# Placement of the tensor engine's waits in the first trips of the expert pipeline

A Trainium2 kernel in raw Bass, reviewed for correctness before it was run.

## The reference

~~~python
import numpy as np
import jax
import jax.numpy as jnp
def _softmax(x, axis=-1):
    return jax.nn.softmax(x, axis=axis)
def _gelu(x):
    return jax.nn.gelu(x, approximate=True)
def _silu(x):
    return jax.nn.silu(x)
def _sigmoid(x):
    return jax.nn.sigmoid(x)
def _layernorm(x, axis=-1, eps=1e-05):
    m = jnp.mean(x, axis=axis, keepdims=True)
    v = jnp.var(x, axis=axis, keepdims=True)
    return (x - m) / jnp.sqrt(v + eps)
def _scatter_add(tgt, idx, src, axis=0):
    return tgt.at[idx].add(src)
def _segment_sum(src, seg, n):
    return jax.ops.segment_sum(src, seg, n)
kernel_name = 'mk_gps_d1_gnn_r8_7035f7'
def setup_inputs(seed: int=0):
    np.random.seed(seed)
    _w = jnp.asarray
    def _rec_inputs():
        import jax
        import jax.numpy as jnp
        _gk = jax.random.key(seed)
        x = 1.271e-05 + 0.05 * jax.random.normal(jax.random.fold_in(_gk, 1), (6250, 256), jnp.float32)
        src = jax.random.randint(jax.random.fold_in(_gk, 2), (100000,), 0, 6250, jnp.int32)
        dst = jax.random.randint(jax.random.fold_in(_gk, 3), (100000,), 0, 6250, jnp.int32)
        _o = jnp.argsort(dst, stable=True)
        src = src[_o]
        dst = dst[_o]
        edge_type_8 = jax.random.randint(jax.random.fold_in(_gk, 12), (100000,), 0, 8, jnp.int32)
        return (x, src, dst, edge_type_8)
    x, src, dst, edge_type_8 = _rec_inputs()
    def _L0_gnn_setup():
        import jax, jax.numpy as jnp
        import numpy as np
        N_NODES = 6250
        N_EDGES = 100000
        N_REL = 8
        HID = 256
        N_BASES = 30
        N_LAYERS = 2
        key = jax.random.key(seed)
        ks = jax.random.split(key, 6)
        edge_index = jax.random.randint(ks[0], (2, N_EDGES), 0, N_NODES)
        edge_type = jax.random.randint(ks[1], (N_EDGES,), 0, N_REL)
        s_w = (6.0 / (HID + HID)) ** 0.5
        emb = jax.random.normal(ks[2], (N_NODES, HID), dtype=jnp.float32) * 0.05
        bases = jax.random.uniform(ks[3], (N_LAYERS, N_BASES, HID, HID), dtype=jnp.float32, minval=-s_w, maxval=s_w)
        coeffs = jax.random.uniform(ks[4], (N_LAYERS, N_REL, N_BASES), dtype=jnp.float32, minval=-0.4, maxval=0.4)
        self_loops = jax.random.uniform(ks[5], (N_LAYERS, HID, HID), dtype=jnp.float32, minval=-s_w, maxval=s_w)
        return {'edge_index': edge_index, 'edge_type': edge_type, 'num_nodes': N_NODES, 'emb': emb, 'bases': bases, 'coeffs': coeffs, 'self_loops': self_loops}
    _L0_gnn_all = _L0_gnn_setup()
    _L0_gnn_in = {k: v for k, v in _L0_gnn_all.items() if k in ('bases', 'coeffs', 'self_loops')}
    del _L0_gnn_all
    def _L0_mix_setup():
        import jax, jax.numpy as jnp
        import numpy as np
        D_MODEL = 256
        NUM_HEADS = 8
        DEPTH = D_MODEL // NUM_HEADS
        B, L = (32, 512)
        def _feature_map(x):
            return jax.nn.elu(x) + 1.0
        key = jax.random.key(seed)
        ks = jax.random.split(key, 9)
        sc = 1.0 / np.sqrt(D_MODEL)
        return {'x': jax.random.normal(ks[0], (B, L, D_MODEL), dtype=jnp.float32), 'wq': jax.random.normal(ks[1], (D_MODEL, D_MODEL), dtype=jnp.float32) * sc, 'bq': jnp.zeros((D_MODEL,), dtype=jnp.float32), 'wk': jax.random.normal(ks[2], (D_MODEL, D_MODEL), dtype=jnp.float32) * sc, 'bk': jnp.zeros((D_MODEL,), dtype=jnp.float32), 'wv': jax.random.normal(ks[3], (D_MODEL, D_MODEL), dtype=jnp.float32) * sc, 'bv': jnp.zeros((D_MODEL,), dtype=jnp.float32), 'wo': jax.random.normal(ks[4], (D_MODEL, D_MODEL), dtype=jnp.float32) * sc, 'bo': jnp.zeros((D_MODEL,), dtype=jnp.float32)}
    _L0_mix_all = _L0_mix_setup()
    _L0_mix_in = {k: v for k, v in _L0_mix_all.items() if k in ('wq', 'bq', 'wk', 'bk', 'wv', 'bv', 'wo', 'bo')}
    del _L0_mix_all
    def _L0_ffn_setup():
        import jax, jax.numpy as jnp
        import numpy as np
        B, K, D = (512, 16, 256)
        E = 32
        H = int(D * 0.25)
        key = jax.random.key(seed)
        ks = jax.random.split(key, 7)
        d_rs = D ** (-0.5)
        h_rs = H ** (-0.5)
        x = jax.random.normal(ks[0], (B, K, D), dtype=jnp.float32)
        router_w = jax.random.uniform(ks[1], (E, D), jnp.float32, -d_rs, d_rs)
        router_b = jax.random.uniform(ks[2], (E,), jnp.float32, -d_rs, d_rs)
        W1 = jax.random.uniform(ks[3], (E, D, H), jnp.float32, -h_rs, h_rs)
        b1 = jax.random.uniform(ks[4], (E, H), jnp.float32, -h_rs, h_rs)
        W2 = jax.random.uniform(ks[5], (E, H, D), jnp.float32, -d_rs, d_rs)
        b2 = jax.random.uniform(ks[6], (E, D), jnp.float32, -d_rs, d_rs)
        return {'x': x, 'router_w': router_w, 'router_b': router_b, 'W1': W1, 'b1': b1, 'W2': W2, 'b2': b2}
    _L0_ffn_all = _L0_ffn_setup()
    _L0_ffn_in = {k: v for k, v in _L0_ffn_all.items() if k in ('router_w', 'router_b', 'W1', 'b1', 'W2', 'b2')}
    del _L0_ffn_all
    return {'x': x, 'src': src, 'dst': dst, 'edge_type_8': edge_type_8, 'L0_gnn_bases': _L0_gnn_in['bases'], 'L0_gnn_coeffs': _L0_gnn_in['coeffs'], 'L0_gnn_self_loops': _L0_gnn_in['self_loops'], 'L0_mix_wq': _L0_mix_in['wq'], 'L0_mix_bq': _L0_mix_in['bq'], 'L0_mix_wk': _L0_mix_in['wk'], 'L0_mix_bk': _L0_mix_in['bk'], 'L0_mix_wv': _L0_mix_in['wv'], 'L0_mix_bv': _L0_mix_in['bv'], 'L0_mix_wo': _L0_mix_in['wo'], 'L0_mix_bo': _L0_mix_in['bo'], 'L0_ffn_router_w': _L0_ffn_in['router_w'], 'L0_ffn_router_b': _L0_ffn_in['router_b'], 'L0_ffn_W1': _L0_ffn_in['W1'], 'L0_ffn_b1': _L0_ffn_in['b1'], 'L0_ffn_W2': _L0_ffn_in['W2'], 'L0_ffn_b2': _L0_ffn_in['b2']}
def reference(x, src, dst, edge_type_8, L0_gnn_bases, L0_gnn_coeffs, L0_gnn_self_loops, L0_mix_wq, L0_mix_bq, L0_mix_wk, L0_mix_bk, L0_mix_wv, L0_mix_bv, L0_mix_wo, L0_mix_bo, L0_ffn_router_w, L0_ffn_router_b, L0_ffn_W1, L0_ffn_b1, L0_ffn_W2, L0_ffn_b2):
    import jax
    import jax.numpy as jnp
    def _L0_gnn_ref(edge_index, edge_type, num_nodes, emb, bases, coeffs, self_loops):
        import jax, jax.numpy as jnp
        import numpy as np
        N_NODES = 6250
        N_EDGES = 100000
        N_REL = 8
        HID = 256
        N_BASES = 30
        N_LAYERS = 2
        src, dst = (edge_index[0], edge_index[1])
        deg = jax.ops.segment_sum(jnp.ones_like(dst, dtype=emb.dtype), dst, num_segments=num_nodes)
        deg_inv = 1.0 / jnp.maximum(deg, 1.0)
        x = emb
        n_layers = bases.shape[0]
        for l in range(n_layers):
            W = jnp.einsum('rb,bio->rio', coeffs[l], bases[l])
            h = jnp.einsum('ni,rio->rno', x, W)
            msg = h[edge_type, src] * deg_inv[dst][:, None]
            agg = jax.ops.segment_sum(msg, dst, num_segments=num_nodes)
            x_new = agg + x @ self_loops[l]
            if l < n_layers - 1:
                x_new = jax.nn.relu(x_new)
            x = x_new
        return x
    def _L0_mix_ref(x, wq, bq, wk, bk, wv, bv, wo, bo):
        import jax, jax.numpy as jnp
        import numpy as np
        D_MODEL = 256
        NUM_HEADS = 8
        DEPTH = D_MODEL // NUM_HEADS
        B, L = (32, 512)
        def _feature_map(x):
            return jax.nn.elu(x) + 1.0
        b, l, _ = x.shape
        q = (x @ wq + bq).reshape(b, l, NUM_HEADS, DEPTH)
        k = (x @ wk + bk).reshape(b, l, NUM_HEADS, DEPTH)
        v = (x @ wv + bv).reshape(b, l, NUM_HEADS, DEPTH)
        q = _feature_map(q)
        k = _feature_map(k)
        kv = jnp.einsum('blhd,blhe->bhde', k, v)
        k_sum = jnp.sum(k, axis=1)
        qkv = jnp.einsum('blhd,bhde->blhe', q, kv)
        normalizer = jnp.einsum('blhd,bhd->blh', q, k_sum) + 1e-06
        out = qkv / normalizer[..., None]
        out = out.reshape(b, l, D_MODEL)
        return out @ wo + bo
    def _L0_ffn_ref(x, router_w, router_b, W1, b1, W2, b2):
        import jax, jax.numpy as jnp
        import numpy as np
        B, K, D = (512, 16, 256)
        E = 32
        H = int(D * 0.25)
        xf = x.reshape(-1, D)
        logits = xf @ router_w.T + router_b
        idx = jnp.argmax(logits, axis=-1)
        w1t = jnp.take(W1, idx, axis=0)
        h = jnp.einsum('nd,ndh->nh', xf, w1t) + jnp.take(b1, idx, axis=0)
        h = jax.nn.relu(h)
        w2t = jnp.take(W2, idx, axis=0)
        out = jnp.einsum('nh,nhd->nd', h, w2t) + jnp.take(b2, idx, axis=0)
        out = jax.nn.relu(out)
        return out.reshape(x.shape)
    edge_index = jnp.stack([src, dst])
    xn = _layernorm(x, axis=-1)
    x = x + _L0_gnn_ref(edge_index, edge_type_8, 6250, xn, L0_gnn_bases, L0_gnn_coeffs, L0_gnn_self_loops) + _L0_mix_ref(xn[None], L0_mix_wq, L0_mix_bq, L0_mix_wk, L0_mix_bk, L0_mix_wv, L0_mix_bv, L0_mix_wo, L0_mix_bo)[0]
    x = x + _L0_ffn_ref(_layernorm(x, axis=-1)[None], L0_ffn_router_w, L0_ffn_router_b, L0_ffn_W1, L0_ffn_b1, L0_ffn_W2, L0_ffn_b2)[0]
    return x
_drawn_inputs = setup_inputs
def setup_inputs(seed=0):
    import zlib
    import numpy as np
    out = dict(_drawn_inputs(seed))
    spreads = {'L0_mix_bq': (0.0, 0.8),
     'L0_mix_bk': (0.0, 0.8),
     'L0_mix_bv': (0.0, 0.1),
     'L0_mix_bo': (0.0, 0.1)}
    factors = {'L0_mix_wq': 3.311, 'L0_ffn_b1': 4.27}
    for name, (base, spread) in spreads.items():
        noise = np.random.default_rng([zlib.crc32(name.encode()), seed]).standard_normal(out[name].shape)
        drawn = base * np.exp(spread * noise) if base else spread * noise
        out[name] = jnp.asarray(drawn.astype(out[name].dtype))
    for name, factor in factors.items():
        out[name] = (out[name] * factor).astype(out[name].dtype)
    return out
~~~

## The kernel before

This version passed the check below.

Parts that the change does not touch are left out, as marked.

~~~python
from contextlib import ExitStack
import numpy as np
import concourse.bass as bass
from concourse import mybir
F32 = mybir.dt.float32
F32R = mybir.dt.float32r
BF16 = mybir.dt.bfloat16
I32 = mybir.dt.int32
ALU = mybir.AluOpType
ACT = mybir.ActivationFunctionType
AX = mybir.AxisListType
ds = bass.ds
P = 128
N, D = 6250, 256
NB = -(-N // P)
NP = NB * P
LAST = N - (NB - 1) * P
H2 = D // P
NE = 100000
NT = -(-NE // P)
R = 8
NBASE = 30
TPG = 4
NG = -(-NT // TPG)
NTP = NG * TPG
RG = 16
FREE = 2
HALF = 2
ROW = D + 4
SKIP = 1 << 20
XS, XG = 40, 4
ZERO = 16
WARM = 116
HD = 32
E, HID = 32, 64
MAXT = (NP + E * (P - 1)) // P
EPS = 1e-5
PAD_DST = 8 * N
# ... lines 39 to 42 left out
SEEN = {}
# ... lines 44 to 46 left out
class Scope:
    def __init__(self, nc, ctx, tag):
        self.nc, self.ctx, self.tag = nc, ctx, tag
    def sb(self, name, shape, dt=F32):
        return self.ctx.enter_context(self.nc.sbuf_tensor(f"{self.tag}_{name}", shape, dt))
    def ps(self, name, shape, dt=F32):
        return self.ctx.enter_context(self.nc.psum_tensor(f"{self.tag}_{name}", shape, dt))
    def sem(self, name):
        return self.nc.alloc_semaphore(f"{self.tag}_{name}")
class Shared:
    def __init__(self, nc, ctx):
# ... lines 58 to 75 left out
        dram = lambda name, shape, dt: nc.dram_tensor(name, shape, dt).ap()
# ... lines 77 to 88 left out
WEIGHTS_IN = 16 * 4
def table_rows(g, l, b):
    return g.table[l][ds(b * (P * R), P * R), :].rearrange("(p r) d -> p (r d)", r=R)
def startup(nc, g, a):
    G = 7
    NCH = NB // G
    PIECE = 2048
    NPC = D * D // 4 // PIECE
    NW = 2 * NPC
    BUF = 3
    AHEAD = 6
    CH = [(lo, lo + 512) for lo in range(0, R * D, 512)]
    NC = len(CH)
    NPAIR = (NB + 1) // 2
    with ExitStack() as ctx:
# ... lines 104 to 132 left out
        x_pad, io, const_ok, e_in = (s.sem(n) for n in ("x_pad", "io", "const_ok", "e_in"))
        var_ok, std_ok, xn_ok, xT_ps, xT_ok = (s.sem(n) for n in ("var_ok", "std_ok", "xn_ok", "xT_ps", "xT_ok"))
        bi_ok, bi_out, bound_in = (s.sem(n) for n in ("bi_ok", "bi_out", "bound_in"))
        cf_zero, cf_in, w_ps, w_sb = (s.sem(n) for n in ("cf_zero", "cf_in", "w_ps", "w_sb"))
# ... lines 137 to 204 left out
        def _(eng):
            V = nc.vector
# ... lines 207 to 258 left out
            for b in range(1, NB):
                low_part(b)
                c, late = divmod(b - 1, 2)
                if c + 2 < NCH:
                    norm(c + 2) if late else stats(c + 2)
                elif c + 2 == NCH and not late:
                    edges()
        @block.tensor
        def _(eng):
            def turn(b):
                if b % G == 0:
                    eng.wait_ge(xn_ok, b // G + 1)
                if b >= 4 and b % 2 == 0:
                    eng.wait_ge(xT_ok, b // 2 - 1)
                for h in range(H2):
                    mm = nc.tensor.transpose(pT[:, b % 4, h * P:(h + 1) * P], xs[:, b, h * P:(h + 1) * P],
# ... lines 275 to 304 left out
            for b in range(NB):
                multiply(b)
                if piece_after(b) is not None:
                    weights(piece_after(b))
                if b + AHEAD < NB:
                    turn(b + AHEAD)
        @block.scalar
        def _(eng):
# ... lines 313 to 315 left out
            def turned(b):
                n = min(2, NB - b)
                eng.wait_ge(xT_ps, b // 2 + 1)
                nc.scalar.copy(g.xT[:, :, b * P:(b + n) * P].rearrange("p h (k n) -> p k h n", k=n),
                               pT[:, b % 4:b % 4 + n, :].rearrange("p k (h n) -> p k h n", h=H2)).then_inc(xT_ok, 1)
            def weights(n):
                if n >= 2:
# ... lines 323 to 330 left out
            def high_part(b):
                eng.wait_ge(xT_ok, b // 2 + 1)
                nc.scalar.copy(high[:, b % 2, :, :], g.xT[:, :, b * P:(b + 1) * P]).then_inc(high_ok, 1)
            def store(b):
# ... lines 335 to 358 left out
            for b in range(NB):
                if b + 1 < NB:
                    high_part(b + 1)
                store(b)
                if piece_after(b) is not None:
                    weights(piece_after(b))
                if b % 2 == 0 and b // 2 + 2 < NCH:
# ... lines 366 to 447 left out
def gnn_first(nc, g, a):
    W = 2
    CW = R * D // (2 * W)
    with ExitStack() as ctx:
# ... lines 452 to 491 left out
        def _(eng):
            ZT = MAXT // ZERO
# ... lines 494 to 513 left out
        def _(eng):
            V = nc.vector
# ... lines 516 to 688 left out
def gnn_second(nc, g, a, r):
    with ExitStack() as ctx:
# ... lines 691 to 724 left out
        FIRST, TURNS, RANKS, END = -5, NB + 2, NB + 4, NB + 5
        C = P // HD
# ... lines 727 to 745 left out
        def _(eng):
            V = nc.vector
# ... lines 748 to 807 left out
                if choice or total:
                    seq(ins)
                if choice:
                    ins = V.tensor_scalar(mine, below[:, :], mx[:, 1, :], None, ALU.is_equal)
                if total:
                    ins = V.bn_aggr(st[:, 6:8], st[:, 0:6])
                if choice or total:
                    seq(ins)
                if choice:
                    ins = V.tensor_tensor(r.acc[:, k, :], r.acc[:, j, :], mine, ALU.add)
                if total:
                    V.tensor_copy(r.x2[:, ds(n - 1, 1), D + 1:D + 3], st[:, 6:8].unsqueeze(1))
                    ins = V.tensor_scalar(xf[:, k, :], x2, st[:, 6:7], None, ALU.subtract)
                if feature or attended or total or choice:
                    ins.then_inc(normed, 1)
            V.memset(r.x2[:, :, D + 3:ROW], 0.0)
            V.tensor_copy(r.x2[:, :, D:D + 1].bitcast(I32), g.nodei[:, :].unsqueeze(2))
            agg.begin(eng)
            V.memset(eps[:, :], EPS).then_inc(eps_ok, 1)
            V.memset(r.acc[:, :, :], 0.0)
            seq(V.tensor_scalar(below[:, :], g.iota[:, 0:E], -float(E), None, ALU.add))
            eng.wait_ge(load, 80)
            steps(eng, step, END)
            agg.end(eng)
        @block.tensor
        def _(eng):
            def step(n, k, there):
                j, more = 1 - k, there(3)
                if there(0):
                    agg.sum(eng, n, k)
                if there(3) or there(1) or there(-2) or there(-5):
                    reach(eng, normed)
                if FIRST < n <= TURNS:
                    reach(eng, copied)
                if there(0):
                    reach(eng, x1T_in[k], 16)
                    for h in range(H2):
                        nc.tensor.matmul(po[:, k, 0:D], turned[:, h, :], wo[:, h, :], start=(h == 0), stop=False)
                    for h in range(H2):
                        mm = nc.tensor.matmul(po[:, k, 0:D], x1T[:, k, h, :], ws[:, h, :], start=False, stop=(h == H2 - 1))
                if there(-5):
                    nc.tensor.matmul(po[:, k, D:D + E], g.one[:, :], r.acc[:, j, :], start=True, stop=False)
                    mm = nc.tensor.matmul(po[:, k, D:D + E], g.notri[:, :], r.oh[:, ds((n - 5) * E, E)], start=False, stop=True)
                for lag, src, at in ((1, on, 0), (-2, xf, H2)):
                    if there(lag):
                        for h in range(H2):
                            mm = nc.tensor.transpose(pT[:, at + h, :], src[:, j, h * P:(h + 1) * P], g.ident[:, :])
                if not more and (there(0) or there(-5)):
                    mm.then_inc(projected, 1)
                if there(-3):
                    for h in range(H2):
                        mm = nc.tensor.matmul(pq[:, D:D + E], turned[:, H2 + h, :], rw[:, h, :], start=(h == 0), stop=(h == H2 - 1))
                if there(5):
                    for o in range(H2):
                        for h in range(H2):
                            mm = nc.tensor.matmul(pq[:, o * P:(o + 1) * P], wq[:, h, o * P:(o + 1) * P], g.xT[:, h, (n + 5) * P:(n + 6) * P],
                                                  start=(h == 0), stop=(h == H2 - 1))
                if n <= TURNS:
                    mm.then_inc(queried, 1)
                if more:
                    for h in range(H2):
                        mm = nc.tensor.matmul(pnd[:, k, h * (P + C):(h + 1) * (P + C)], qf[:, j, h, :], g.kvn[:, h, :],
                                              start=True, stop=True)
                    mm.then_inc(projected, 1)
            eng.wait_ge(q_in, 32)
            eng.wait_ge(load, 80)
            steps(eng, step, RANKS)
            eng.sem_inc(agg.groups_in, -NG)
        @block.scalar
        def _(eng):
            def step(n, k, there):
                reach(eng, queried)
                if there(5):
                    for h in range(H2):
                        nc.scalar.activation(qe[:, k, h, :], pq[:, h * P:(h + 1) * P], ACT.Exp, bias=bq[:, h:h + 1])
                        ins = nc.scalar.activation(qr[:, k, h, :], pq[:, h * P:(h + 1) * P], ACT.Relu, bias=bq[:, h:h + 1])
                if there(-3):
                    nc.scalar.copy(lg[:, k, :], pq[:, D:D + E])
                    var = r.x2[:, ds(n - 3, 1), D + 2:D + 3].rearrange("p o d -> p (o d)")
                    ins = nc.scalar.activation(sd[:, k, :], var, ACT.Sqrt, bias=eps[:, :])
                if there(5) or there(-3):
                    ins.then_inc(grown, 1)
                lo, hi = (0 if there(1) else H2), (2 * H2 if there(-2) else H2)
                if lo < hi:
                    ins = nc.scalar.copy(turned[:, lo:hi, :], pT[:, lo:hi, :])
                else:
                    ins = nc.scalar.copy(idle[:, :], bq[:, 0:1])
                if n < TURNS:
                    ins.then_inc(copied, 1)
                if there(0):
                    rows = LAST if n == NB - 1 else P
                    eng.dma_start(xb[0:rows, k, :], a["x"][ds(n * P, rows), :]).then_inc(xb_in[k], 16)
                if there(1):
                    eng.dma_start(x1T[:, 1 - k, :, :].rearrange("p h n -> p (h n)"), g.x1T[ds((n + 1) * P, P), :]).then_inc(x1T_in[1 - k], 16)
            eng.wait_ge(q_in, 32)
            eng.wait_ge(eps_ok, 1)
            steps(eng, step, TURNS)
class Routed:
    def __init__(self, s):
        self.x2 = s.sb("x2", [P, NB, ROW])
        self.oh = s.sb("oh", [P, NB * E], BF16)
        self.rank = s.sb("rank", [P, NB])
        self.acc = s.sb("acc", [P, 2, E], BF16)
def experts(nc, g, a, r, out):
    with ExitStack() as ctx:
        s = Scope(nc, ctx, "exp")
        less = s.sb("less", [P, E, E])
        part = s.sb("part", [P, NB * E])
        tl = s.sb("tl", [1, MAXT, E])
        cnt = s.sb("cnt", [P, 4, E])
        cnti = s.sb("cnti", [P, 2, E], I32)
        pos = s.sb("pos", [P, 2, NB])
        posi = s.sb("posi", [P, NB], I32)
        te = s.sb("te", [1, MAXT])
        tei = s.sb("tei", [1, MAXT], I32)
        flat = g.xT[:, :, :].rearrange("p h n -> p (h n)")
        xb = flat[:, 0:XS * ROW].rearrange("p (t d) -> p t d", d=ROW)
        w1 = s.sb("w1", [P, E, H2 * HID + 1])
        w2 = s.sb("w2", [HID + 1, E, D])
        ws = s.sb("ws", [P, 3, 2, H2 * HID + 1])
        xf = s.sb("xf", [P, 8, D])
        xT = flat[:, XS * ROW:XS * ROW + 4 * D].rearrange("p (k i h n) -> p k i h n", k=2, i=2, h=H2)
        hT = s.sb("hT", [HID + 1, 2, 2, P])
        psum = s.ps("psum", [P, 8, 512])
        pc = psum
        pT, ph, py = psum[:, 0:2, :], psum[0:HID, 2:4, :], psum[:, 4:6, :]
        cnt_ps, pos_ok, tiles_ok, ones_ok, nearly = (s.sem(n) for n in ("cnt_ps", "pos_ok", "tiles_ok", "ones_ok", "nearly"))
        dve_own, scattered = g.dve_own, g.scattered
        xf_ok, xT_ps, xT_ok, h_ps, h_ok, y_ps, y_ok = (s.sem(n) for n in (
            "xf_ok", "xT_ps", "xT_ok", "h_ps", "h_ok", "y_ps", "y_ok"))
        x_in = [s.sem(f"x_in{k}") for k in range(XS // XG)]
        w_in = s.sem("w_in")
        landed = [s.sem(f"landed{k}") for k in range(XS)]
        block = ctx.enter_context(nc.Block())
        EARLY = 8
        PAIRS = MAXT // 2
        def experts_of(eng, t):
            return nc.values_load_multi_w_load_instructions(
                tei[0:1, t:t + XG], engines=[eng.engine], min_val=0, max_val=E - 1,
                skip_runtime_bounds_check_because="a tile's expert is limited to E - 1 when it is made")[1]
        @block.sync
        def _(eng):
            eng.dma_start(w1[:, :, :], a["ffn_first"]).then_inc(w_in, 16)
            eng.dma_start(w2[:, :, :], a["ffn_second"]).then_inc(w_in, 16)
            eng.wait_ge(scattered, 16 * NB)
            for c in range(MAXT // XG):
                lo = c * XG % XS
                for u in range(lo, lo + XG):
                    if c * XG >= XS:
                        eng.wait_ge(landed[u], 16 * (c * XG // XS))
                eng.dma_start(xb[:, lo:lo + XG, :], g.bucket[c * XG * P:(c + 1) * XG * P, :].rearrange("(t p) d -> p t d", p=P)
                              ).then_inc(x_in[c % (XS // XG)], 16)
            for k in range(XS):
                eng.wait_ge(landed[k], 16 * (MAXT // XS))
        @block.gpsimd
        def _(eng):
            for b in range(NB):
                if b == 0 or b == EARLY:
                    eng.wait_ge(pos_ok, 1 if b == 0 else 2)
                eng.indirect_dma_start(g.bucket[:, :], bass.IndirectOffsetOnAxis(ap=posi[:, b:b + 1], axis=0),
                                       r.x2[:, b, :], None).then_inc(scattered, 16)
                if b == NB - 5:
                    eng.sem_inc(nearly, 1)
            for t in range(MAXT):
                eng.wait_ge(y_ok, t + 1)
                eng.indirect_dma_start(out[:, :], bass.IndirectOffsetOnAxis(ap=xb[:, t % XS, D:D + 1].bitcast(I32), axis=0),
                                       xb[:, t % XS, 0:D], None, bounds_check=N - 1, oob_is_err=False
                                       ).then_inc(landed[t % XS], 16)
        @block.tensor
        def _(eng):
            def turn(p):
                for i in range(2):
                    for h in range(H2):
                        mm = nc.tensor.transpose(pT[:, p % 2, i * D + h * P:i * D + (h + 1) * P],
                                                 xf[:, (2 * p + i) % 8, h * P:(h + 1) * P], g.ident[:, :])
                mm.then_inc(xT_ps, 1)
            def hidden(p):
                for i in range(2):
                    for h in range(H2):
                        mm = nc.tensor.matmul(ph[:, p % 2, i * P:(i + 1) * P], ws[:, p % 3, i, h * HID:(h + 1) * HID],
                                              xT[:, p % 2, i, h, :], start=(h == 0), stop=(h == H2 - 1))
                mm.then_inc(h_ps, 1)
            def result(p):
                for i in range(2):
                    mm = nc.tensor.matmul(py[:, p % 2, i * D:(i + 1) * D], hT[:, p % 2, i, :],
                                          w2[:, ds(of[2 * p // XG][(2 * p + i) % XG], 1), :].rearrange("p o d -> p (o d)"),
                                          start=True, stop=True)
                mm.then_inc(y_ps, 1)
            nc.tensor.matmul(pc[:, 4, 0:E], g.one[:, :], r.acc[:, (NB + 3) % 2, :], start=True, stop=True).then_inc(cnt_ps, 1)
            eng.wait_ge(tiles_ok, 1)
            eng.wait_ge(w_in, 32)
            of = []
            eng.wait_ge(nearly, 1)
            for n in range(WARM):
                nc.tensor.matmul(psum[:, 6 + n % 2, :], g.one[:, :], r.oh[:, 0:512], start=True, stop=True)
            for p in range(PAIRS + 2):
                if 2 * p % XG == 0 and p < PAIRS:
                    of.append(experts_of(eng, 2 * p))
                if p >= 4:
                    eng.wait_ge(y_ok, 2 * p - 6)
                if p >= 2:
                    eng.wait_ge(h_ok, p - 1)
                if 1 <= p < PAIRS + 1:
                    eng.wait_ge(xT_ok, p)
                if p < PAIRS:
                    eng.wait_ge(xf_ok, 2 * p + 2)
                    turn(p)
                if 1 <= p < PAIRS + 1:
                    hidden(p - 1)
                if p >= 2:
                    result(p - 2)
        @block.vector
        def _(eng):
            V = nc.vector
            def seq(ins):
                ins.then_inc(dve_own, 1)
                reach(eng, dve_own)
            def norm(t):
                if t % XG == 0:
                    eng.wait_ge(x_in[t % XS // XG], 16 * (t // XS + 1))
                if t >= 8 and t % 2 == 0:
                    eng.wait_ge(xT_ps, t // 2 - 3)
                x = xb[:, t % XS, :]
                V.tensor_scalar(xf[:, t % 8, :], x[:, 0:D], x[:, D + 1:D + 2], x[:, D + 2:D + 3],
                                ALU.subtract, ALU.mult).then_inc(xf_ok, 1)
            def result(p):
                eng.wait_ge(y_ps, p + 1)
                for i in range(2):
                    x = xb[:, (2 * p + i) % XS, 0:D]
                    V.scalar_tensor_tensor(out=x, in0=py[:, p % 2, i * D:(i + 1) * D], scalar=0.0, in1=x,
                                           op0=ALU.max, op1=ALU.add).then_inc(y_ok, 1)
            row = g.iota[:, 0:E]
            V.memset(hT[HID:HID + 1, :, :, :], 1.0).then_inc(ones_ok, 1)
            seq(V.tensor_tensor(less[:, :, :], row.unsqueeze(1).to_broadcast([P, E, E]),
                                row.unsqueeze(2).to_broadcast([P, E, E]), ALU.is_lt))
            eng.wait_ge(cnt_ps, 1)
            seq(V.tensor_scalar(cnt[:, 0, :], pc[:, 4, 0:E], float(P - 1), None, ALU.add))
            seq(V.tensor_copy(cnti[:, 0, :], cnt[:, 0, :]))
            seq(V.tensor_scalar(cnti[:, 1, :], cnti[:, 0, :], 7, None, ALU.logical_shift_right))
            seq(V.tensor_copy(cnt[:, 1, :], cnti[:, 1, :]))
            seq(V.tensor_tensor(less[:, :, :], less[:, :, :], cnt[:, 1, :].unsqueeze(1).to_broadcast([P, E, E]), ALU.mult))
            seq(V.tensor_reduce(cnt[:, 2, :], less[:, :, :], AX.X, ALU.add))
            seq(V.tensor_scalar(cnt[:, 3, :], cnt[:, 2, :], float(P), None, ALU.mult))
            by_block = lambda ap, lo, hi: ap[:, lo * E:hi * E].rearrange("p (b e) -> p b e", e=E)
            for lo, hi in ((0, EARLY), (EARLY, NB)):
                seq(V.tensor_tensor(by_block(part, lo, hi), by_block(r.oh, lo, hi),
                                    cnt[:, 3, :].unsqueeze(1).to_broadcast([P, hi - lo, E]), ALU.mult))
                seq(V.tensor_reduce(pos[:, 0, lo:hi], by_block(part, lo, hi), AX.X, ALU.add))
                seq(V.tensor_tensor(pos[:, 1, lo:hi], pos[:, 0, lo:hi], r.rank[:, lo:hi], ALU.add))
                V.tensor_copy(posi[:, lo:hi], pos[:, 1, lo:hi]).then_inc(pos_ok, 1)
            seq(V.tensor_tensor(cnt[:, 0, :], cnt[:, 1, :], cnt[:, 2, :], ALU.add))
            seq(V.tensor_tensor(tl[:, :, :], cnt[0:1, 0, :].unsqueeze(1).to_broadcast([1, MAXT, E]),
                                g.iota[0:1, 0:MAXT].unsqueeze(2).to_broadcast([1, MAXT, E]), ALU.is_le))
            seq(V.tensor_reduce(te[:, :], tl[:, :, :], AX.X, ALU.add))
            V.tensor_scalar(tei[:, :], te[:, :], float(E - 1), None, ALU.min).then_inc(tiles_ok, 1)
            for t in range(6):
                norm(t)
            for p in range(PAIRS):
                for t in (2 * p + 6, 2 * p + 7):
                    if t < MAXT:
                        norm(t)
                result(p)
        @block.scalar
        def _(eng):
            def turned(p):
                if 2 * p % XG == 0:
                    of.append(experts_of(eng, 2 * p))
                if p >= 2:
                    eng.wait_ge(h_ps, p - 1)
                for i in range(2):
                    nc.scalar.copy(ws[:, p % 3, i, :].unsqueeze(1), w1[:, ds(of[-1][(2 * p + i) % XG], 1), :])
                eng.wait_ge(xT_ps, p + 1)
                nc.scalar.copy(xT[:, p % 2, :, :, :], pT[:, p % 2, :].rearrange("p (i h n) -> p i h n", i=2, h=H2)).then_inc(xT_ok, 1)
            def hidden(p):
                if p >= 2:
                    eng.wait_ge(y_ps, p - 1)
                eng.wait_ge(h_ps, p + 1)
                for i in range(2):
                    ins = nc.scalar.activation(hT[0:HID, p % 2, i, :], ph[:, p % 2, i * P:(i + 1) * P], ACT.Relu,
                                               bias=ws[0:HID, p % 3, i, H2 * HID:])
                ins.then_inc(h_ok, 1)
            eng.wait_ge(ones_ok, 1)
            eng.wait_ge(tiles_ok, 1)
            eng.wait_ge(w_in, 32)
            of = []
            for p in range(PAIRS + 1):
                if p < PAIRS:
                    turned(p)
                if p >= 1:
                    hidden(p - 1)
def program(nc, a, out):
    with ExitStack() as ctx:
        SEEN.clear()
        g = Shared(nc, ctx)
        had = nc.snapshot_sems()
        startup(nc, g, a)
        nc.clear_and_free_semaphores(nc.allocated_since(had))
        nc.all_engine_barrier()
        gnn_first(nc, g, a)
        r = Routed(Scope(nc, ctx, "rt"))
        gnn_second(nc, g, a, r)
        nc.clear_and_free_semaphores(nc.allocated_since(had))
        nc.all_engine_barrier()
        experts(nc, g, a, r, out)
def by_partition(edges, fill):
    padded = np.full((NTP * P,), fill, edges.dtype)
    padded[:NE] = edges
    return np.ascontiguousarray(padded.reshape(NTP, P).T)
def kernel(**inputs):
    import concourse.bacc as bacc
    from concourse.bass_utils import run_bass_kernel_spmd
    layout = dict(inputs)
    layout["src"] = by_partition(np.asarray(inputs["src"]), 0)
    layout["dst"] = by_partition(np.asarray(inputs["dst"]), PAD_DST)
    layout["edge_type_8"] = by_partition(np.asarray(inputs["edge_type_8"]), 0)
    layout["L0_gnn_coeffs"] = np.asarray(inputs["L0_gnn_coeffs"]).transpose(0, 2, 1)
    layout["L0_mix_bq"] = np.asarray(inputs["L0_mix_bq"]).reshape(H2, P).T
    layout["L0_ffn_router_w"] = np.asarray(inputs["L0_ffn_router_w"]).T
    first = np.zeros((P, E, H2 * HID + 1), np.float32)
    first[:, :, :H2 * HID] = np.asarray(layout.pop("L0_ffn_W1")).reshape(E, H2, P, HID).transpose(2, 0, 1, 3).reshape(P, E, H2 * HID)
    first[:HID, :, H2 * HID] = np.asarray(layout.pop("L0_ffn_b1")).T
    layout["ffn_first"] = first
    layout["ffn_second"] = np.concatenate([np.asarray(layout.pop("L0_ffn_W2")).transpose(1, 0, 2),
                                           np.asarray(layout.pop("L0_ffn_b2"))[None]])
    nc = bacc.Bacc("TRN2", target_bir_lowering=False, num_devices=1)
    arrays, a = {}, {}
    for name, value in layout.items():
        value = np.ascontiguousarray(value)
        arrays[f"in_{name}"] = value
        a[name] = nc.dram_tensor(f"in_{name}", value.shape, mybir.dt.from_np(value.dtype), kind="ExternalInput").ap()
    out = nc.dram_tensor("out", (N, D), F32, kind="ExternalOutput").ap()
    program(nc, a, out)
    result = run_bass_kernel_spmd(nc, [arrays], core_ids=[0])
    return result.results[0]["out"]
~~~

## The change

The expert loop on the tensor engine runs three stages per trip: transpose pair p, first matmul of pair p-1, second matmul of pair p-2. While the pipeline fills (p below 4), each wait is placed directly before the stage that consumes its result, so the next pair's transposes can issue while the scalar engine still evacuates earlier pairs. From p = 4 on, the waits stay grouped at the head of the trip as before. The aim is a shorter ramp with no change to steady state.

~~~diff
--- before.py
+++ after.py
@@ -1004,18 +1004,23 @@
                 if 2 * p % XG == 0 and p < PAIRS:
                     of.append(experts_of(eng, 2 * p))
                 if p >= 4:
                     eng.wait_ge(y_ok, 2 * p - 6)
-                if p >= 2:
+                filled = p >= 4
+                if filled:
                     eng.wait_ge(h_ok, p - 1)
-                if 1 <= p < PAIRS + 1:
-                    eng.wait_ge(xT_ok, p)
+                    if p < PAIRS + 1:
+                        eng.wait_ge(xT_ok, p)
                 if p < PAIRS:
                     eng.wait_ge(xf_ok, 2 * p + 2)
                     turn(p)
                 if 1 <= p < PAIRS + 1:
+                    if not filled:
+                        eng.wait_ge(xT_ok, p)
                     hidden(p - 1)
                 if p >= 2:
+                    if not filled:
+                        eng.wait_ge(h_ok, p - 1)
                     result(p - 2)
         @block.vector
         def _(eng):
             V = nc.vector
~~~

## The check

The check is the build for the chip, then a run in the instruction-level simulator with its race detector on. The run must end, and the outputs must be finite and agree with the reference within bounds. The ways it can end:

A. it passes
B. a data race: two accesses to the same memory (SBUF, PSUM or DRAM) that nothing orders, a PSUM bank conflict among them
C. a semaphore race: a wait that different increments can meet, or an increment or clear that is not ordered with a wait and can change what the wait sees
D. deadlock or hang: instructions wait on each other for ever, whether the build finds the cycle, the simulator stops, or the run times out
E. NaN or inf turns up in an output or on the way
F. wrong values: finite, but they differ from the reference by more than the check allows
G. a read of memory that was never written or still holds another tile's data, or an access out of bounds
H. the build refuses the kernel: no space, an operand or instruction that the hardware rules do not allow, or a check of the builder such as low-precision accumulation
I. the chip stops the program with an error

## The review, before the run

Only the tensor block of `experts` changes. With NP = 6272, MAXT = 10336 // 128 = 80 and PAIRS = 40, so p runs from 0 to 41. Waits move only in trips 1 to 3.

**New tensor order**
- p=0: xf_ok≥2, turn(0).
- p=1: xf_ok≥4, turn(1), xT_ok≥1, hidden(0).
- p=2: xf_ok≥6, turn(2), xT_ok≥2, hidden(1), h_ok≥1, result(0).
- p=3: xf_ok≥8, turn(3), xT_ok≥3, hidden(2), h_ok≥2, result(1).
- p=4: y_ok≥2, h_ok≥3, xT_ok≥4, xf_ok≥10, then the stages as before.

**pT, banks 0 and 1 (least trusted).** `turn(p)` overwrites `pT[:, p % 2, ...]`, which the scalar engine reads in `turned(p-2)`. The wait that used to stand before `turn(2)` is now behind it.
- turn(2) reuses bank 0 and needs xT_ok≥1. Trip 1 waits for that before hidden(0), earlier in the same instruction stream.
- turn(3) reuses bank 1 and needs xT_ok≥2, waited in trip 2.
- turn(4) needs 3 and has waited for 4.
- turn(1) may overlap `turned(0)`, and turn(2) may overlap `turned(1)`. Each such pair uses different banks, so there is no PSUM collision as the Trainium skill's PSUM page defines one (same bank and quadrant).

**ph, banks 2 and 3.** hidden(1) at p=2 no longer follows h_ok≥1, but it is the first write of bank 3, while the scalar `hidden(0)` reads bank 2. hidden(2) rewrites bank 2 and needs h_ok≥1, waited in trip 2 before result(0). hidden(3) rewrites bank 3 and needs h_ok≥2, waited in trip 3.

**py, banks 4 and 5.** result(0) and result(1) are first uses in the loop. Bank 4 held `pc[:, 4, 0:E]`, which the vector engine reads before `tiles_ok`, and the tensor engine waits for `tiles_ok`. result(2) needs y_ok≥2, and `2 * p - 6` at p=4 is 2. The warming matmuls use banks 6 and 7.

**SBUF operands**
- hidden(p-1) reads `xT` and `ws` of pair p-1. The scalar engine writes both before its xT_ok increment, and xT_ok≥p stands before hidden(p-1) in every trip.
- result(p-2) reads `hT`. h_ok≥p-1 stands before it in every trip, and `ones_ok` reaches it through the scalar engine.
- `xf` is covered by `xf_ok`, and its reuse by the vector's wait on `xT_ps` at `t // 2 - 3`.
- Scalar rewrites of `xT` and `ws` wait `h_ps` ≥ p-1. Rewrites of `hT` wait `y_ps` ≥ p-1. Neither relied on the moved waits.

**Progress.** The waits only move later on the tensor engine. Six `norm` calls give xf_ok 6 without any tensor work, enough for turn(0) to turn(2). Norms 6 and 7 precede the vector's `result(0)`, so xf_ok reaches 8 with no wait on `y_ps`. The scalar's turned(2) needs h_ps≥1 and xT_ps≥3, given by hidden(0) and turn(2). Its hidden(1) needs h_ps≥2, which hidden(1) in trip 2 gives before the tensor asks for h_ok≥2. No cycle appears.

**Tail.** At p=40 the filled branch waits h_ok≥39 and xT_ok≥40. At p=41 it waits only h_ok≥40, because `p < PAIRS + 1` fails. Both match the version before.

**Semaphores.** `xT_ok` and `h_ok` are raised only by the scalar engine, and `xf_ok` and `y_ok` only by the vector engine, in program order. Increments and targets are unchanged, and no clear follows this block.

**Build and values.** There are no new instructions, operands or buffers. A wait directly before `hidden` or `result` already occurred at p=40 and p=41. The `start`/`stop` flags, the register loads in `of` and the arithmetic are the same.

Chances: A 95%, B 2%, C 0.5%, D 1%, E 0.2%, F 0.5%, G 0.3%, H 0.4%, I 0.1%.

Forecast: A

## The result

The version failed with a data race.

~~~text
RaceCondition: Single-core race (core 0)
WRITE(exp_ws) without proper synchronization with prior op READ(exp_ws) which is Activation instruction #1416, but this WRITE is only synchronized with Activation instructions through #1415.
Prior Instruction I-31213 : ACT Activation wait:S[exp_h_ps]>=1 out=[dt.float32@exp_hT_set:[[512, 64], [1, 128]]] in=[dt.float32@exp_psum_set+1024:[[4096, 64], [1, 128]], dt.float32@exp_ws_set+128:[[774, 64], [1, 1]], 1, 0] func=ActivationFunctionType.Relu 
Current Instruction I-31245 : ACT TensorCopy out=[dt.float32@exp_ws_set:[[774, 128], [1, 129]]] in=[dt.float32@exp_w1_set:R[Activation_tmp_31250][[4128, 128], [1, 129]]] 
~~~

## The repair

A later version passed the same check. Against the failing version:

~~~diff
--- before.py
+++ after.py
@@ -918,19 +918,19 @@
         cnti = s.sb("cnti", [P, 2, E], I32)
         pos = s.sb("pos", [P, 2, NB])
         posi = s.sb("posi", [P, NB], I32)
         te = s.sb("te", [1, MAXT])
         tei = s.sb("tei", [1, MAXT], I32)
         flat = g.xT[:, :, :].rearrange("p h n -> p (h n)")
         xb = flat[:, 0:XS * ROW].rearrange("p (t d) -> p t d", d=ROW)
         w1 = s.sb("w1", [P, E, H2 * HID + 1])
         w2 = s.sb("w2", [HID + 1, E, D])
-        ws = s.sb("ws", [P, 3, 2, H2 * HID + 1])
+        ws = s.sb("ws", [P, 4, 2, H2 * HID + 1])
         xf = s.sb("xf", [P, 8, D])
         xT = flat[:, XS * ROW:XS * ROW + 4 * D].rearrange("p (k i h n) -> p k i h n", k=2, i=2, h=H2)
         hT = s.sb("hT", [HID + 1, 2, 2, P])
         psum = s.ps("psum", [P, 8, 512])
         pc = psum
         pT, ph, py = psum[:, 0:2, :], psum[0:HID, 2:4, :], psum[:, 4:6, :]
         cnt_ps, pos_ok, tiles_ok, ones_ok, nearly = (s.sem(n) for n in ("cnt_ps", "pos_ok", "tiles_ok", "ones_ok", "nearly"))
         dve_own, scattered = g.dve_own, g.scattered
         xf_ok, xT_ps, xT_ok, h_ps, h_ok, y_ps, y_ok = (s.sem(n) for n in (
@@ -978,19 +978,19 @@
             def turn(p):
                 for i in range(2):
                     for h in range(H2):
                         mm = nc.tensor.transpose(pT[:, p % 2, i * D + h * P:i * D + (h + 1) * P],
                                                  xf[:, (2 * p + i) % 8, h * P:(h + 1) * P], g.ident[:, :])
                 mm.then_inc(xT_ps, 1)
             def hidden(p):
                 for i in range(2):
                     for h in range(H2):
-                        mm = nc.tensor.matmul(ph[:, p % 2, i * P:(i + 1) * P], ws[:, p % 3, i, h * HID:(h + 1) * HID],
+                        mm = nc.tensor.matmul(ph[:, p % 2, i * P:(i + 1) * P], ws[:, p % 4, i, h * HID:(h + 1) * HID],
                                               xT[:, p % 2, i, h, :], start=(h == 0), stop=(h == H2 - 1))
                 mm.then_inc(h_ps, 1)
             def result(p):
                 for i in range(2):
                     mm = nc.tensor.matmul(py[:, p % 2, i * D:(i + 1) * D], hT[:, p % 2, i, :],
                                           w2[:, ds(of[2 * p // XG][(2 * p + i) % XG], 1), :].rearrange("p o d -> p (o d)"),
                                           start=True, stop=True)
                 mm.then_inc(y_ps, 1)
             nc.tensor.matmul(pc[:, 4, 0:E], g.one[:, :], r.acc[:, (NB + 3) % 2, :], start=True, stop=True).then_inc(cnt_ps, 1)
@@ -1074,28 +1074,28 @@
                 result(p)
         @block.scalar
         def _(eng):
             def turned(p):
                 if 2 * p % XG == 0:
                     of.append(experts_of(eng, 2 * p))
                 if p >= 2:
                     eng.wait_ge(h_ps, p - 1)
                 for i in range(2):
-                    nc.scalar.copy(ws[:, p % 3, i, :].unsqueeze(1), w1[:, ds(of[-1][(2 * p + i) % XG], 1), :])
+                    nc.scalar.copy(ws[:, p % 4, i, :].unsqueeze(1), w1[:, ds(of[-1][(2 * p + i) % XG], 1), :])
                 eng.wait_ge(xT_ps, p + 1)
                 nc.scalar.copy(xT[:, p % 2, :, :, :], pT[:, p % 2, :].rearrange("p (i h n) -> p i h n", i=2, h=H2)).then_inc(xT_ok, 1)
             def hidden(p):
                 if p >= 2:
                     eng.wait_ge(y_ps, p - 1)
                 eng.wait_ge(h_ps, p + 1)
                 for i in range(2):
                     ins = nc.scalar.activation(hT[0:HID, p % 2, i, :], ph[:, p % 2, i * P:(i + 1) * P], ACT.Relu,
-                                               bias=ws[0:HID, p % 3, i, H2 * HID:])
+                                               bias=ws[0:HID, p % 4, i, H2 * HID:])
                 ins.then_inc(h_ok, 1)
             eng.wait_ge(ones_ok, 1)
             eng.wait_ge(tiles_ok, 1)
             eng.wait_ge(w_in, 32)
             of = []
             for p in range(PAIRS + 1):
                 if p < PAIRS:
                     turned(p)
                 if p >= 1:
~~~

## Which parts matter

Each of these was run through the same check:

- only the part of the repair at lines 987 to 987 (from `mm = nc.tensor.matmul(ph[:, p % 2, i * P:(i + 1) * P], ws[:, p % 3, i,`) of the failing version: was refused by the build ("IndexError: index 3 for dimension 1 is out of range [0, 3) for [128, 3, 2, 129]. Note bass does not support negative indexing. /   line 1116, in program: experts(nc, g, a, r, out) /   line 976, in experts: @block.tensor")
- only the part of the repair at lines 1083 to 1083 (from `nc.scalar.copy(ws[:, p % 3, i, :].unsqueeze(1), w1[:, ds(of[-1][(2 * p`) of the failing version: was refused by the build ("IndexError: index 3 for dimension 1 is out of range [0, 3) for [128, 3, 2, 129]. Note bass does not support negative indexing. /   line 1116, in program: experts(nc, g, a, r, out) /   line 1075, in experts: @block.scalar")
- only the part of the repair at lines 1092 to 1092 (from `bias=ws[0:HID, p % 3, i, H2 * HID:])`) of the failing version: was refused by the build ("IndexError: index 3 for dimension 1 is out of range [0, 3) for [128, 3, 2, 129]. Note bass does not support negative indexing. /   line 1116, in program: experts(nc, g, a, r, out) /   line 1075, in experts: @block.scalar")
- the repair without its part at lines 927 to 927 (from `ws = s.sb("ws", [P, 3, 2, H2 * HID + 1])`) of the failing version: was refused by the build ("IndexError: index 3 for dimension 1 is out of range [0, 3) for [128, 3, 2, 129]. Note bass does not support negative indexing. /   line 1116, in program: experts(nc, g, a, r, out) /   line 976, in experts: @block.tensor")
- the repair without its part at lines 987 to 987 (from `mm = nc.tensor.matmul(ph[:, p % 2, i * P:(i + 1) * P], ws[:, p % 3, i,`) of the failing version: failed with a data race ("RaceCondition: Single-core race (core 0) / READ(exp_ws) without proper synchronization with prior op WRITE(exp_ws) which is Activation instruction #1428, but this READ is only synchronized with Activation instructions through #1427. / Prior Instruction I-31275 : ACT TensorCopy out=[dt.float32@exp_ws_set:[[1032, 128], [1, 129]]] in=[dt.float32@exp_w1_set:R[Activation_tmp_31280][[4128, 128], [1, 129]]] ")
- the repair without its part at lines 1092 to 1092 (from `bias=ws[0:HID, p % 3, i, H2 * HID:])`) of the failing version: failed with a data race ("RaceCondition: Single-core race (core 0) / READ(exp_ws) without proper synchronization with prior op WRITE(exp_ws) which is Activation instruction #1428, but this READ is only synchronized with Activation instructions through #1427. / Prior Instruction I-31275 : ACT TensorCopy out=[dt.float32@exp_ws_set:[[1032, 128], [1, 129]]] in=[dt.float32@exp_w1_set:R[Activation_tmp_31280][[4128, 128], [1, 129]]] ")

## Why

The fault is in the ring of expert weights, `ws`, which has three slots. Two engines read each slot. The tensor engine's `hidden(p)` takes the weights as its matmul operand. The scalar engine's `hidden(p)` takes the bias column through `bias=ws[0:HID, p % 3, i, H2 * HID:]`. The scalar engine writes the slot again in `turned(p + 3)`.

The only semaphore wait in `turned` that stands before the `ws` copies is `eng.wait_ge(h_ps, p - 1)`. For `turned(3)`, which rewrites slot 0, that is h_ps ≥ 2: the tensor engine has finished `hidden(1)`. This covers the tensor reader of slot 0. It covers the scalar reader, `hidden(0)`, only if the tensor engine saw `h_ok` ≥ 1 before it issued `hidden(1)`.

Before the change, trip 2 waited `h_ok` ≥ 1 at its head, so h_ps ≥ 2 implied that the bias read was complete. In general h_ps ≥ p-1 implied h_ok ≥ p-2, which is scalar `hidden(p-3)`, the last reader of the slot, with no margin.

After the change, trip 2 runs `turn(2)`, xT_ok ≥ 2 and `hidden(1)`, and only then waits `h_ok` ≥ 1 for `result(0)`. The implication is gone. No other wait on the scalar engine replaces it in time. `turned(2)` needs h_ps ≥ 1 and xT_ps ≥ 3, `hidden(1)` needs h_ps ≥ 2, and none of these now follows `h_ok` ≥ 1. In `turned(3)`, xT_ps ≥ 4 would bring the order, since `turn(3)` follows trip 2's wait, but it stands after the `ws` copies.

The message agrees. The prior read waits h_ps ≥ 1, reads `psum` at 1024 (bank 2) and `ws` at 128 (slot 0, i = 0, bias column), which is scalar `hidden(0)`. The write goes to the start of `ws`, which is `turned(3)` with i = 0. The scalar instruction just before `hidden(0)` in code order is the `xT` copy of `turned(1)`, which raises `xT_ok` to 2. That fits "only synchronized with Activation instructions through #1415".

By the code, `turned(4)` has the same defect on slot 1. It needs h_ps ≥ 3, but `hidden(2)` in trip 3 now precedes `h_ok` ≥ 2. From `turned(5)` on, the waits at the head of trips p ≥ 4 restore the order. The tool stopped at the first case, so the second is not run.

The repair gives `ws` a fourth slot and indexes it with `% 4` in three places. `turned(3)` then writes a fresh slot. `turned(4)` rewrites slot 0 with h_ps ≥ 3, and `hidden(2)` in trip 3 follows trip 2's `h_ok` ≥ 1. `turned(5)` rewrites slot 1 with h_ps ≥ 4, and `hidden(3)` follows `h_ok` ≥ 3. The missing order exists again, with nothing to spare at `turned(4)` and one trip to spare from `turned(5)` on, so this is a cure, and the later waits stay.

The four lines work as one, and none is unrelated. Without the larger allocation, index 3 is refused. Any one of the three index lines alone is refused for the same reason. With line 987 or 1092 left at `% 3`, a new race appears. Pair 3 would then be read from slot 0, which `turned(4)` writes.

The enlarged allocation alone, and the repair without line 1083, are not shown. Putting `h_ok` ≥ p-1 back before `hidden(p - 1)` in trips 2 and 3 should also work by the same argument; not run.

## On a chip

Probably harmless, but not settled: the write and the read it must follow are both on the scalar engine, which the Trainium skill's page "TensorE: Matmul & The Clock Gate" calls strict FIFO, and several scalar instructions stand between them in the code. Nothing shown measures a write overtaking an earlier bias read on that engine, so the ordering that the checker asks for is not proven unnecessary.

## The review in hindsight

The review forecast A and gave B 2%. The step that went wrong is "Scalar rewrites of `xT` and `ws` wait `h_ps` ≥ p-1. Rewrites of `hT` wait `y_ps` ≥ p-1. Neither relied on the moved waits." It is false of `ws`.

The review names only the tensor matmul as a reader of `ws`. The bias argument in the scalar `hidden` is a second reader, and `h_ps` says nothing about it directly. The link from `h_ps` to that read ran through the tensor engine's `h_ok` wait, one of the two waits that the change moved. The review did note that "hidden(1) at p=2 no longer follows h_ok≥1", but it pursued only the PSUM banks from there.

Two printed things pointed to it before any run. Listing every use of `ws` with slot p % 3 gives `turned(3)` against scalar `hidden(0)`, and the scalar waits between them (h_ps ≥ 1, xT_ps ≥ 3, h_ps ≥ 2) all meet increments that do not follow `h_ok` ≥ 1. The vector block's `seq`, which follows an instruction with a wait on its own engine's semaphore, shows that this code does not take program order on one engine as enough for a read after a write, so a write after a read on one engine had to be checked too.

## What to carry to other kernels

When a wait is moved later, look beyond the buffers that its own engine touches next. List every wait elsewhere that meets an increment issued after the old position, and ask what that increment used to imply. For each ring buffer, list all readers on all engines, bias and scalar operands included, and check that the wait before reuse covers each one, the writing engine's own reads among them. If a ring of n slots is covered with no margin, moving a wait by one stage can require one slot more.
